# Full four-layer GNN stack kernel: sparse edge-list first layer with scatter to a dense gate matrix, a dense fallback arm, then one propagation and two attention layers

A Trainium2 kernel in Tile, reviewed for correctness before it was run.

## The reference

~~~python
import numpy as np
import jax
import jax.numpy as jnp
def _softmax(x, axis=-1):
    return jax.nn.softmax(x, axis=axis)
def _gelu(x):
    return jax.nn.gelu(x, approximate=True)
def _silu(x):
    return jax.nn.silu(x)
def _sigmoid(x):
    return jax.nn.sigmoid(x)
def _layernorm(x, axis=-1, eps=1e-5):
    m = jnp.mean(x, axis=axis, keepdims=True)
    v = jnp.var(x, axis=axis, keepdims=True)
    return (x - m) / jnp.sqrt(v + eps)
def _scatter_add(tgt, idx, src, axis=0):
    return tgt.at[idx].add(src)
def _segment_sum(src, seg, n):
    return jax.ops.segment_sum(src, seg, n)
kernel_name = 'mk_adj_seq_d4_adj_256_2b3c46'
def setup_inputs(seed: int = 0):
    np.random.seed(seed)
    _w = jnp.asarray
    def _rec_inputs():
        import jax
        import jax.numpy as jnp
        _gk = jax.random.key(seed)
        x = -9.806e-05 + 1 * jax.random.normal(jax.random.fold_in(_gk, 1), (16, 1024, 256), jnp.float32)
        _a = jax.random.bernoulli(jax.random.fold_in(_gk, 2), 0.0078125, (1024, 1024))
        _a = jnp.logical_or(_a, jnp.swapaxes(_a, -1, -2))
        _a = jnp.logical_or(_a, jnp.eye(1024, dtype=bool))
        _af = _a.astype(jnp.float32)
        _af = _af * jax.random.uniform(jax.random.fold_in(_gk, 3), (1024, 1024), jnp.float32, 0.05, 0.189921)
        adj = _af
        return x, adj
    x, adj = _rec_inputs()
    def _L0_gnn_setup():
        import jax, jax.numpy as jnp
        import numpy as np
        B, C, D = (16, 128, 256)
        key = jax.random.key(seed)
        ks = jax.random.split(key, 12)
        s = 0.05
        return {'h_t': jax.random.normal(ks[0], (B, C, D), jnp.float32), 'A_a': jax.random.normal(ks[1], (C, C), jnp.float32) * s, 'A_m': jax.random.normal(ks[2], (C, C), jnp.float32) * s, 'W1': jax.random.normal(ks[3], (2 * D, D), jnp.float32) * s, 'b1': jax.random.normal(ks[4], (D,), jnp.float32) * s, 'W2': jax.random.normal(ks[5], (D, 1), jnp.float32) * s, 'b2': jax.random.normal(ks[6], (1,), jnp.float32) * s, 'Wa': jax.random.normal(ks[7], (D, D), jnp.float32) * s, 'ba': jax.random.normal(ks[8], (D,), jnp.float32) * s, 'Wm': jax.random.normal(ks[9], (D, D), jnp.float32) * s, 'bm': jax.random.normal(ks[10], (D,), jnp.float32) * s, 'beta1': jnp.float32(1.0), 'beta2': jnp.float32(1.0), 'beta3': jnp.float32(1.0)}
    _L0_gnn_all = _L0_gnn_setup()
    _L0_gnn_in = {k: v for k, v in _L0_gnn_all.items() if k in ('W1', 'b1', 'W2', 'b2', 'Wa', 'ba', 'Wm', 'bm', 'beta1', 'beta2', 'beta3', )}
    del _L0_gnn_all
    def _L1_gnn_setup():
        import jax, jax.numpy as jnp
        import numpy as np
        B, K, D = (32768, 16, 256)
        key = jax.random.key(seed)
        k1, k2, k3, k4 = jax.random.split(key, 4)
        z = jax.random.normal(k1, (B, K, D), dtype=jnp.float32)
        A = jax.random.uniform(k2, (K, K), dtype=jnp.float32)
        W = jax.random.normal(k3, (D, D), dtype=jnp.float32) * (1.0 / np.sqrt(D))
        b = jax.random.normal(k4, (D,), dtype=jnp.float32) * 0.01
        return {'z': z, 'A': A, 'W': W, 'b': b}
    _L1_gnn_all = _L1_gnn_setup()
    _L1_gnn_in = {k: v for k, v in _L1_gnn_all.items() if k in ('W', 'b', )}
    del _L1_gnn_all
    def _L2_gnn_setup():
        import jax, jax.numpy as jnp
        import numpy as np
        B, N, D_IN, D_OUT = (4, 4096, 256, 256)
        key = jax.random.key(seed)
        k1, k2, k3, k4, k5 = jax.random.split(key, 5)
        return {'data': jax.random.normal(k1, (B, N, D_IN), dtype=jnp.float32), 'bias1': jax.random.normal(k2, (N, N), dtype=jnp.float32), 'W1': jax.random.normal(k3, (D_OUT, D_IN), dtype=jnp.float32) * (1.0 / np.sqrt(D_IN)), 'W2': jax.random.normal(k4, (D_OUT,), dtype=jnp.float32) * (1.0 / np.sqrt(D_OUT)), 'b2': jax.random.normal(k5, (1,), dtype=jnp.float32) * 0.01, 'bias2': jnp.zeros((D_OUT,), dtype=jnp.float32)}
    _L2_gnn_all = _L2_gnn_setup()
    _L2_gnn_in = {k: v for k, v in _L2_gnn_all.items() if k in ('W1', 'W2', 'b2', 'bias2', )}
    del _L2_gnn_all
    def _L3_gnn_setup():
        import jax, jax.numpy as jnp
        import numpy as np
        B, N, D_IN, D_OUT = (4, 4096, 256, 256)
        key = jax.random.key(seed)
        k1, k2, k3, k4, k5 = jax.random.split(key, 5)
        return {'data': jax.random.normal(k1, (B, N, D_IN), dtype=jnp.float32), 'bias1': jax.random.normal(k2, (N, N), dtype=jnp.float32), 'W1': jax.random.normal(k3, (D_OUT, D_IN), dtype=jnp.float32) * (1.0 / np.sqrt(D_IN)), 'W2': jax.random.normal(k4, (D_OUT,), dtype=jnp.float32) * (1.0 / np.sqrt(D_OUT)), 'b2': jax.random.normal(k5, (1,), dtype=jnp.float32) * 0.01, 'bias2': jnp.zeros((D_OUT,), dtype=jnp.float32)}
    _L3_gnn_all = _L3_gnn_setup()
    _L3_gnn_in = {k: v for k, v in _L3_gnn_all.items() if k in ('W1', 'W2', 'b2', 'bias2', )}
    del _L3_gnn_all
    return {
        "x": x,
        "adj": adj,
        "L0_gnn_W1": _L0_gnn_in["W1"],
        "L0_gnn_b1": _L0_gnn_in["b1"],
        "L0_gnn_W2": _L0_gnn_in["W2"],
        "L0_gnn_b2": _L0_gnn_in["b2"],
        "L0_gnn_Wa": _L0_gnn_in["Wa"],
        "L0_gnn_ba": _L0_gnn_in["ba"],
        "L0_gnn_Wm": _L0_gnn_in["Wm"],
        "L0_gnn_bm": _L0_gnn_in["bm"],
        "L0_gnn_beta1": _L0_gnn_in["beta1"],
        "L0_gnn_beta2": _L0_gnn_in["beta2"],
        "L0_gnn_beta3": _L0_gnn_in["beta3"],
        "L1_gnn_W": _L1_gnn_in["W"],
        "L1_gnn_b": _L1_gnn_in["b"],
        "L2_gnn_W1": _L2_gnn_in["W1"],
        "L2_gnn_W2": _L2_gnn_in["W2"],
        "L2_gnn_b2": _L2_gnn_in["b2"],
        "L2_gnn_bias2": _L2_gnn_in["bias2"],
        "L3_gnn_W1": _L3_gnn_in["W1"],
        "L3_gnn_W2": _L3_gnn_in["W2"],
        "L3_gnn_b2": _L3_gnn_in["b2"],
        "L3_gnn_bias2": _L3_gnn_in["bias2"],
    }
def reference(x, adj, L0_gnn_W1, L0_gnn_b1, L0_gnn_W2, L0_gnn_b2, L0_gnn_Wa, L0_gnn_ba, L0_gnn_Wm, L0_gnn_bm, L0_gnn_beta1, L0_gnn_beta2, L0_gnn_beta3, L1_gnn_W, L1_gnn_b, L2_gnn_W1, L2_gnn_W2, L2_gnn_b2, L2_gnn_bias2, L3_gnn_W1, L3_gnn_W2, L3_gnn_b2, L3_gnn_bias2):
    import jax
    import jax.numpy as jnp
    def _L0_gnn_ref(h_t, A_a, A_m, W1, b1, W2, b2, Wa, ba, Wm, bm, beta1, beta2, beta3):
        import jax, jax.numpy as jnp
        import numpy as np
        B, C, D = (16, 128, 256)
        d = h_t.shape[-1]
        pre_u = jnp.einsum('bud,dk->buk', h_t, W1[:d])
        pre_v = jnp.einsum('bvd,dk->bvk', h_t, W1[d:])
        hidden = jax.nn.relu(pre_u[:, :, None, :] + pre_v[:, None, :, :] + b1)
        S = jax.nn.sigmoid(jnp.einsum('buvk,ko->buvo', hidden, W2)[..., 0] + b2[0])
        a_t = jnp.einsum('buv,bud->bvd', S * A_a, h_t)
        m_t = jnp.einsum('uv,bud->bvd', A_m, h_t) * h_t
        z_t = beta1 * h_t + beta2 * (jnp.einsum('bvd,de->bve', a_t, Wa) + ba) + beta3 * (jnp.einsum('bvd,de->bve', m_t, Wm) + bm)
        return z_t
    def _L1_gnn_ref(z, A, W, b):
        import jax, jax.numpy as jnp
        import numpy as np
        B, K, D = (32768, 16, 256)
        msg = jnp.einsum('ij,bjd->bid', A, z)
        msg = jnp.einsum('bid,ed->bie', msg, W) + b
        return z + jax.nn.relu(msg)
    def _L2_gnn_ref(data, bias1, W1, W2, b2, bias2):
        import jax, jax.numpy as jnp
        import numpy as np
        B, N, D_IN, D_OUT = (4, 4096, 256, 256)
        feats = jnp.einsum('bni,oi->bno', data, W1)
        f1 = jnp.einsum('bno,o->bn', feats, W2) + b2[0]
        logits = f1[:, :, None] + f1[:, None, :]
        coefs = jax.nn.softmax(jax.nn.leaky_relu(logits) + bias1, axis=-1)
        vals = jnp.einsum('bij,bjo->bio', coefs, feats)
        return vals + bias2 + data
    def _L3_gnn_ref(data, bias1, W1, W2, b2, bias2):
        import jax, jax.numpy as jnp
        import numpy as np
        B, N, D_IN, D_OUT = (4, 4096, 256, 256)
        feats = jnp.einsum('bni,oi->bno', data, W1)
        f1 = jnp.einsum('bno,o->bn', feats, W2) + b2[0]
        logits = f1[:, :, None] + f1[:, None, :]
        coefs = jax.nn.softmax(jax.nn.leaky_relu(logits) + bias1, axis=-1)
        vals = jnp.einsum('bij,bjo->bio', coefs, feats)
        return vals + bias2 + data
    x = _L0_gnn_ref(x, adj, adj, L0_gnn_W1, L0_gnn_b1, L0_gnn_W2, L0_gnn_b2, L0_gnn_Wa, L0_gnn_ba, L0_gnn_Wm, L0_gnn_bm, L0_gnn_beta1, L0_gnn_beta2, L0_gnn_beta3)
    x = _L1_gnn_ref(x, adj, L1_gnn_W, L1_gnn_b)
    x = _L2_gnn_ref(x, adj, L2_gnn_W1, L2_gnn_W2, L2_gnn_b2, L2_gnn_bias2)
    x = _L3_gnn_ref(x, adj, L3_gnn_W1, L3_gnn_W2, L3_gnn_b2, L3_gnn_bias2)
    return x
~~~

## The kernel

A first version; none has passed the check yet.

The kernel evaluates the first layer's pairwise gate only where `adj` is nonzero. It extracts up to 32 neighbours per row, packs slots 16 to 31 into a compact table of quads, gathers node projections, scores them, and scatters the gates into a zeroed dense matrix that matmuls then consume. A runtime flag selects a dense all-pairs arm when the lists do not fit. Batches run in groups, so that scoring and projection of later groups overlap the matmul layers of the current one.

~~~python
from contextlib import ExitStack
import concourse.bass as bass
import concourse.tile as tile
from concourse import mybir
from concourse._compat import with_exitstack
from concourse.expressions import smin
from concourse.masks import make_identity
F32 = mybir.dt.float32
I32 = mybir.dt.int32
U32 = mybir.dt.uint32
AF = mybir.ActivationFunctionType
ALU = mybir.AluOpType
AX = mybir.AxisListType
P = 128
GROUPS = (2, 2, 4, 4, 4)
SLOTS = 32
FIRST = 16
EXTRA = SLOTS - FIRST
QUAD = 4
NG = EXTRA // QUAD
XT = 6
ZW = 2048
def bcast_rows(a: bass.AP, n: int) -> bass.AP:
    return bass.AP(tensor=a.tensor, offset=a.offset, ap=[[0, P], [1, n]])
def after(tc, ins, others, kind, why):
    dep = mybir.DependencyInfo(kind, mybir.DependencyReason.DATA)
    for o in others:
        tc.add_manual_dep(ins.ins, o.ins.name, dep, reason=why)
class Scatters:
    def __init__(self, tc, key):
        self.tc, self.key, self.all, self.ended = tc, key, [], None
    def add(self, ins):
        tc = self.tc
        tc.declare_no_dep(ins.ins, group=self.key, reason="distinct rows")
        tc.add_to_no_dep_group(self.key, ins.ins)
        if self.all:
            after(tc, ins, self.all[:1], mybir.DependencyClass.NoSync, "behind the first scatter")
        self.all.append(ins)
    def before(self, reader):
        after(self.tc, reader, self.all, mybir.DependencyClass.Sync, "reads what was scattered")
@with_exitstack
def gnn_stack_kernel(
    ctx: ExitStack,
    tc: tile.TileContext,
    x: bass.AP,
    adj: bass.AP,
    g0_W1: bass.AP,
    g0_b1: bass.AP,
    g0_W2: bass.AP,
    g0_b2: bass.AP,
    g0_Wa: bass.AP,
    g0_ba: bass.AP,
    g0_Wm: bass.AP,
    g0_bm: bass.AP,
    g0_beta1: bass.AP,
    g0_beta2: bass.AP,
    g0_beta3: bass.AP,
    g1_W: bass.AP,
    g1_b: bass.AP,
    g2_W1: bass.AP,
    g2_W2: bass.AP,
    g2_b2: bass.AP,
    g2_bias2: bass.AP,
    g3_W1: bass.AP,
    g3_W2: bass.AP,
    g3_b2: bass.AP,
    g3_bias2: bass.AP,
    out: bass.AP,
):
    nc = tc.nc
    B, N, D = x.shape
    NT = N // P
    DH = D // P
    HN = 512
    NV = N // HN
    HT = HN // P
    const = ctx.enter_context(tc.tile_pool(name="const", bufs=1))
    dram = ctx.enter_context(tc.tile_pool(name="dram", bufs=1, space=bass.MemoryType.DRAM))
    psum = ctx.enter_context(tc.tile_pool(name="psum", bufs=6, space=bass.MemoryType.PSUM))
    small = ctx.enter_context(tc.tile_pool(name="small", bufs=4))
    def bank():
        return psum.tile([P, HN], F32, tag="bank", name="bank")
    turn = [0]
    def evacuate(dst, src):
        turn[0] += 1
        if turn[0] % 2:
            nc.vector.tensor_copy(dst, src)
        else:
            nc.scalar.activation(dst, src, AF.Copy)
    adj_sb = const.tile([P, NT, N], F32, name="adj_sb")
    adj_v = adj.rearrange("(t p) v -> p t v", p=P)
    for t in range(NT):
        nc.sync.dma_start(adj_sb[:, t, :], adj_v[:, t, :])
    w1 = const.tile([P, DH, 2, D], F32, name="w1")
    for s in range(2):
        nc.scalar.dma_start(w1[:, :, s, :], g0_W1[s * D : (s + 1) * D].rearrange("(c p) k -> p c k", p=P))
    wa = const.tile([P, DH, D], F32, name="wa")
    nc.scalar.dma_start(wa, g0_Wa.rearrange("(c p) k -> p c k", p=P))
    wm = const.tile([P, DH, D], F32, name="wm")
    nc.scalar.dma_start(wm, g0_Wm.rearrange("(c p) k -> p c k", p=P))
    ident = const.tile([P, P], F32, name="ident")
    make_identity(nc, ident)
    def column(a, name):
        t = const.tile([P, DH], F32, name=name)
        nc.scalar.dma_start(t, a.rearrange("(h p) -> p h", p=P))
        return t
    def everywhere(a, n, name):
        t = const.tile([P, n], F32, name=name)
        nc.scalar.dma_start(t, bcast_rows(a, n))
        return t
    b1r = everywhere(g0_b1, D, "b1r")
    w2r = everywhere(g0_W2.rearrange("d o -> (d o)"), D, "w2r")
    b1c = column(g0_b1, "b1c")
    w2c = column(g0_W2.rearrange("d o -> (d o)"), "w2c")
    bac = column(g0_ba, "bac")
    bmc = column(g0_bm, "bmc")
    l1b = column(g1_b, "l1b")
    b2s = everywhere(g0_b2, 1, "b2s")
    beta1 = everywhere(g0_beta1, 1, "beta1")
    beta2 = everywhere(g0_beta2, 1, "beta2")
    beta3 = everywhere(g0_beta3, 1, "beta3")
    nb2 = const.tile([P, 1], F32, name="nb2")
    nc.vector.tensor_scalar(nb2, b2s, -1.0, None, ALU.mult)
    nc.vector.tensor_scalar(wa, wa, beta2, None, ALU.mult)
    nc.vector.tensor_scalar(wm, wm, beta3, None, ALU.mult)
    zbias = const.tile([P, DH], F32, name="zbias")
    nc.vector.tensor_scalar(zbias, bac, beta2, None, ALU.mult)
    nc.vector.scalar_tensor_tensor(zbias, bmc, beta3, zbias, ALU.mult, ALU.add)
    def transpose_weight(dst, src):
        ps = bank()
        for dh in range(DH):
            for eh in range(DH):
                at = (dh * DH + eh) * P
                nc.tensor.transpose(ps[:, at : at + P], src[:, eh, dh * P : (dh + 1) * P], ident)
        nc.scalar.activation(dst, ps.rearrange("p (h d) -> p h d", h=DH), AF.Copy)
    def gat_weights(prep, W1, W2, b2, bias2, name):
        nat = load_natural(prep, W1)
        w2 = column(W2, f"{name}_w2")
        wT = const.tile([P, DH, D + 1], F32, name=f"{name}_wT")
        transpose_weight(wT[:, :, :D], nat)
        ps = bank()
        for dh in range(DH):
            for oh in range(DH):
                nc.tensor.matmul(
                    ps[:, dh : dh + 1], nat[:, oh, dh * P : (dh + 1) * P], w2[:, oh : oh + 1],
                    start=oh == 0, stop=oh == DH - 1,
                )
        nc.vector.tensor_copy(wT[:, :, D], ps[:, :DH])
        rows = const.tile([P, DH, P], F32, name=f"{name}_rows")
        for dh in range(DH):
            nc.vector.tensor_copy(rows[:, dh, :], wT[:, dh, D : D + 1].to_broadcast([P, P]))
        return wT, rows, everywhere(b2, 1, f"{name}_b2"), column(bias2, f"{name}_bias2c")
    def load_natural(prep, a):
        t = prep.tile([P, DH, D], F32, tag="nat", name="nat")
        nc.scalar.dma_start(t, a.rearrange("(c p) k -> p c k", p=P))
        return t
    hT_d = dram.tile([B, P, DH * N], F32, name="hT_d")
    adjT_d = dram.tile([NT, P, N], F32, name="adjT_d")
    pre = []
    first = 0
    for g, gb in enumerate(GROUPS):
        u_d = dram.tile([N, gb * D], F32, name=f"u{g}_d")
        v_d = dram.tile([N, gb * D], F32, name=f"v{g}_d")
        pre.append((first, gb, u_d, v_d))
        first += gb
    assert first == B
    DUMP = N * N
    dense = {}
    for gb in sorted(set(GROUPS)):
        n = min(2, GROUPS.count(gb))
        dense[gb] = [dram.tile([DUMP + P, gb], F32, name=f"dense{gb}_{i}_d") for i in range(n)]
    TABLE = NG * NT * P
    WORDS = 16
    extra_d = dram.tile([TABLE + P, WORDS], F32, name="extra_d")
    slot_v = const.tile([P, NT, SLOTS], U32, name="slot_v")
    slot_a = const.tile([P, NT, SLOTS], F32, name="slot_a")
    slot_at = const.tile([P, NT, SLOTS], U32, name="slot_at")
    x_node = const.tile([P, XT, 1 + QUAD], U32, name="x_node")
    x_at = const.tile([P, XT, QUAD], U32, name="x_at")
    x_a = const.tile([P, XT, QUAD], F32, name="x_a")
    def load_h(pool, b):
        h = pool.tile([P, NT, D], F32, tag="wide", name="h")
        nc.sync.dma_start(h, x[b].rearrange("(t p) d -> p t d", p=P))
        return h
    def before_edges(pool, g, bl):
        b0, gb, u_d, v_d = pre[g]
        b = b0 + bl
        h = load_h(pool, b)
        hT = pool.tile([P, DH * N], F32, tag="wide", name="hT").rearrange("p (h n) -> p h n", h=DH)
        for v in range(NV):
            for dh in range(DH):
                ps = bank()
                for c in range(HT):
                    t = v * HT + c
                    nc.tensor.transpose(ps[:, c * P : (c + 1) * P], h[:, t, dh * P : (dh + 1) * P], ident)
                evacuate(hT[:, dh, v * HN : (v + 1) * HN], ps)
            yield
        nc.sync.dma_start(hT_d[b], hT.rearrange("p h n -> p (h n)"))
        for half in range(NV):
            st = pool.tile([P, HT, 2, D], F32, tag="wide", name="st")
            for c in range(HT):
                t = half * HT + c
                ps = bank()
                for dh in range(DH):
                    nc.tensor.matmul(
                        ps, hT[:, dh, t * P : (t + 1) * P], w1[:, dh, :, :].rearrange("p s k -> p (s k)"),
                        start=dh == 0, stop=dh == DH - 1,
                    )
                nc.vector.tensor_tensor(st[:, c, 0, :], ps[:, :D], b1r, ALU.add)
                nc.scalar.activation(st[:, c, 1, :], ps[:, D:], AF.Copy)
                yield
            for side, d in ((0, u_d), (1, v_d)):
                view = d.rearrange("(t p) (c k) -> p t c k", p=P, c=gb)
                nc.sync.dma_start(view[:, half * HT : (half + 1) * HT, bl, :], st[:, :, side, :])
    with tc.tile_pool(name="prep", bufs=2) as prep, tc.tile_pool(name="prep1", bufs=1) as prep1:
        ones = prep1.tile([P, P], F32, name="ones")
        nc.gpsimd.memset(ones, 1.0)
        below = prep1.tile([P, P], F32, name="below")
        nc.gpsimd.affine_select(
            out=below, in_=ones, pattern=[[1, P]], compare_op=ALU.is_gt, fill=0.0, base=0, channel_multiplier=-1,
        )
        node = prep1.tile([P, NT], F32, name="node")
        nc.gpsimd.iota(node, pattern=[[P, NT]], base=0, channel_multiplier=1, allow_small_or_imprecise_dtypes=True)
        node_row = prep1.tile([P, NT], F32, name="node_row")
        nc.vector.tensor_scalar(node_row, node, float(N), None, ALU.mult)
        spare = prep1.tile([P, 1], F32, name="spare")
        nc.gpsimd.iota(spare, pattern=[[0, 1]], base=0, channel_multiplier=1, allow_small_or_imprecise_dtypes=True)
        spare_row = prep1.tile([P, 1], F32, name="spare_row")
        nc.vector.tensor_scalar(spare_row, spare, float(TABLE), None, ALU.add)
        empty = prep1.tile([P, XT, WORDS], F32, name="empty")
        nc.gpsimd.memset(empty, 0.0)
        for q in range(QUAD):
            for i in range(XT):
                nc.vector.tensor_scalar(
                    empty[:, i, 1 + 2 * QUAD + q : 2 + 2 * QUAD + q], spare, float(DUMP), None, ALU.add
                )
        nc.sync.dma_start(extra_d[: XT * P].rearrange("(i p) w -> p i w", p=P), empty)
        zero = prep1.tile([P, 2048], F32, name="zero")
        nc.gpsimd.memset(zero, 0.0)
        for gb in sorted(dense):
            for d in dense[gb]:
                flat = d[:DUMP].rearrange("(c p r) b -> c p (r b)", p=P, r=2048 // gb)
                for c in range(flat.shape[0]):
                    nc.scalar.dma_start(flat[c], zero)
        l1wT = const.tile([P, DH, D], F32, name="l1wT")
        transpose_weight(l1wT, load_natural(prep, g1_W))
        gat2 = gat_weights(prep, g2_W1, g2_W2, g2_b2, g2_bias2, "g2")
        gat3 = gat_weights(prep, g3_W1, g3_W2, g3_b2, g3_bias2, "g3")
        def transposed_adj():
            for jt in range(NT):
                st = prep.tile([P, N], F32, tag="adjT", name="adjT")
                for v in range(NV):
                    ps = bank()
                    for c in range(HT):
                        it = v * HT + c
                        nc.tensor.transpose(ps[:, c * P : (c + 1) * P], adj_sb[:, it, jt * P : (jt + 1) * P], ident)
                    nc.scalar.activation(st[:, v * HN : (v + 1) * HN], ps, AF.Copy)
                nc.sync.dma_start(adjT_d[jt], st)
                yield
        there = prep1.tile([P, NT], F32, name="there")
        def edges():
            for t in range(NT):
                row = adj_sb[:, t, :]
                left = prep.tile([P, N], F32, tag="left", name="left")
                nc.vector.tensor_scalar(
                    left, row, 0.0, 0.0, ALU.not_equal, ALU.add, accum_out=there[:, t : t + 1]
                )
                src = row
                for r in range(SLOTS // 8):
                    s = slice(8 * r, 8 * r + 8)
                    nc.vector.max(out=slot_a[:, t, s], in_=src)
                    nc.vector.max_index(slot_v[:, t, s], slot_a[:, t, s], src)
                    if r < SLOTS // 8 - 1:
                        nc.vector.match_replace(
                            out=left, in_to_replace=slot_a[:, t, s], in_values=src, imm_value=-1.0
                        )
                        src = left
                nc.vector.tensor_scalar(
                    slot_at[:, t, :], slot_v[:, t, :], node_row[:, t : t + 1], None, ALU.add
                )
                yield
        with tc.tile_pool(name="early", bufs=5) as early:
            work = [before_edges(early, 0, bl) for bl in range(GROUPS[0])]
            work += [transposed_adj()]
            work += [before_edges(early, 1, bl) for bl in range(GROUPS[1])]
            for _ in edges():
                for _ in range(6):
                    while work and next(work[0], 0) == 0:
                        work.pop(0)
            for w in work:
                for _ in w:
                    pass
        full = prep1.tile([P, NG, NT], F32, name="full")
        for q in range(NG):
            nc.vector.tensor_scalar(full[:, q, :], slot_a[:, :, FIRST + QUAD * q], 0.0, None, ALU.is_gt)
        flags = full.rearrange("p g t -> p (g t)")
        NF = NG * NT
        ps = bank()
        nc.tensor.matmul(ps[:, :NF], below, flags, start=True, stop=True)
        ps2 = bank()
        nc.tensor.matmul(ps2[:, :NF], ones, flags, start=True, stop=True)
        total = prep1.tile([P, NF], F32, name="total")
        nc.vector.tensor_copy(total, ps2[:, :NF])
        run = total
        step = 1
        while step < NF:
            nxt = prep1.tile([P, NF], F32, name=f"run{step}")
            nc.vector.tensor_copy(nxt[:, :step], run[:, :step])
            nc.vector.tensor_tensor(nxt[:, step:], run[:, step:], run[:, : NF - step], ALU.add)
            run = nxt
            step *= 2
        to = prep1.tile([P, NF], F32, name="to")
        nc.vector.tensor_tensor(to, run, total, ALU.subtract)
        nc.vector.tensor_tensor(to, to, ps[:, :NF], ALU.add)
        nc.vector.tensor_scalar(to, to, spare_row, None, ALU.subtract)
        nc.vector.tensor_tensor(to, to, flags, ALU.mult)
        to_u = prep1.tile([P, NF], U32, name="to_u")
        nc.vector.tensor_scalar(to_u, to, spare_row, None, ALU.add)
        rows = prep1.tile([P, NG, NT, WORDS], F32, name="xrows")
        nc.gpsimd.memset(rows, 0.0)
        for q in range(NG):
            s = slice(FIRST + QUAD * q, FIRST + QUAD * (q + 1))
            nc.vector.tensor_copy(rows[:, q, :, 0], node)
            nc.vector.tensor_copy(rows[:, q, :, 1 : 1 + QUAD], slot_v[:, :, s])
            nc.vector.tensor_copy(rows[:, q, :, 1 + QUAD : 1 + 2 * QUAD], slot_a[:, :, s])
            nc.vector.tensor_copy(rows[:, q, :, 1 + 2 * QUAD : 1 + 3 * QUAD], slot_at[:, :, s])
        put = Scatters(tc, "extra rows")
        for q in range(NG):
            for t in range(NT):
                k = q * NT + t
                put.add(nc.gpsimd.indirect_dma_start(
                    out=extra_d[:], out_offset=bass.IndirectOffsetOnAxis(ap=to_u[:, k : k + 1], axis=0),
                    in_=rows[:, q, t, :], in_offset=None,
                ))
        got = prep1.tile([P, XT, WORDS], F32, name="got")
        put.before(nc.sync.dma_start(got, extra_d[: XT * P].rearrange("(i p) w -> p i w", p=P)))
        nc.vector.tensor_copy(x_node, got[:, :, : 1 + QUAD])
        nc.vector.tensor_copy(x_a, got[:, :, 1 + QUAD : 1 + 2 * QUAD])
        nc.vector.tensor_copy(x_at, got[:, :, 1 + 2 * QUAD : 1 + 3 * QUAD])
        held = prep1.tile([P, NT, SLOTS], F32, name="held")
        nc.vector.tensor_scalar(held, slot_a, 0.0, None, ALU.is_gt)
        counts = prep1.tile([P, 2], F32, name="counts")
        nc.vector.tensor_reduce(counts[:, 0:1], held, AX.XY, ALU.add)
        nc.vector.tensor_reduce(counts[:, 1:2], there, AX.X, ALU.add)
        missed = prep1.tile([P, 1], F32, name="missed")
        nc.vector.tensor_tensor(missed, counts[:, 0:1], counts[:, 1:2], ALU.not_equal)
        ps3 = bank()
        nc.tensor.matmul(ps3[:, :1], ones, missed, start=True, stop=True)
        fits = prep1.tile([P, 1], F32, name="fits")
        nc.vector.tensor_scalar(fits, run[:, NF - 1 : NF], float(XT * P), None, ALU.is_le)
        ok = const.tile([P, 1], I32, name="ok")
        nc.vector.scalar_tensor_tensor(ok, ps3[:, :1], 0.0, fits, ALU.is_equal, ALU.mult)
    listed = nc.values_load(ok[0:1, 0:1], min_val=0, max_val=1)
    def layers(pools, b, edge_sums, h, hT):
        wide, row, part = pools
        def wtile(name):
            return wide.tile([P, DH * N], F32, tag="wide", name=name)
        def feat_major(name):
            return wtile(name).rearrange("p (h n) -> p h n", h=DH)
        def node_major(name):
            return wtile(name).rearrange("p (t d) -> p t d", t=NT)
        mT = feat_major("mT")
        for dh in range(DH):
            for v in range(NV):
                cols = slice(v * HN, (v + 1) * HN)
                ps = bank()
                for ut in range(NT):
                    nc.tensor.matmul(
                        ps, h[:, ut, dh * P : (dh + 1) * P], adj_sb[:, ut, cols],
                        start=ut == 0, stop=ut == NT - 1,
                    )
                nc.vector.tensor_tensor(mT[:, dh, cols], ps, hT[:, dh, cols], ALU.mult)
                yield
        for dh in range(DH):
            nc.scalar.activation(hT[:, dh, :], hT[:, dh, :], AF.Identity, bias=zbias[:, dh : dh + 1], scale=beta1)
        aT = feat_major("aT")
        yield from edge_sums(h, aT)
        zT = feat_major("zT")
        for v in range(NV):
            cols = slice(v * HN, (v + 1) * HN)
            for eh in range(DH):
                ps = bank()
                for i, (w, src) in enumerate(((wm, mT), (wa, aT))):
                    for dh in range(DH):
                        nc.tensor.matmul(
                            ps, w[:, dh, eh * P : (eh + 1) * P], src[:, dh, cols],
                            start=i == 0 and dh == 0, stop=i == 1 and dh == DH - 1,
                        )
                nc.vector.tensor_tensor(zT[:, eh, cols], ps, hT[:, eh, cols], ALU.add)
                yield
        y = node_major("y")
        for jt in range(NT):
            ps = bank()
            for dh in range(DH):
                nc.tensor.matmul(
                    ps[:, :D], zT[:, dh, jt * P : (jt + 1) * P], l1wT[:, dh, :],
                    start=dh == 0, stop=dh == DH - 1,
                )
            evacuate(y[:, jt, :], ps[:, :D])
            if jt % 2:
                yield
        x1T = feat_major("x1T")
        for v in range(NV):
            cols = slice(v * HN, (v + 1) * HN)
            sums = [bank() for _ in range(DH)]
            for jt in range(NT):
                a = part.tile([P, HN], F32, tag="part", name="adjT_in")
                nc.sync.dma_start(a, adjT_d[jt][:, cols])
                for eh in range(DH):
                    nc.tensor.matmul(
                        sums[eh], y[:, jt, eh * P : (eh + 1) * P], a, start=jt == 0, stop=jt == NT - 1,
                    )
                if jt % 4 == 3:
                    yield
            for eh in range(DH):
                nc.scalar.activation(x1T[:, eh, cols], sums[eh], AF.Relu, bias=l1b[:, eh : eh + 1])
                nc.vector.tensor_tensor(x1T[:, eh, cols], x1T[:, eh, cols], zT[:, eh, cols], ALU.add)
            yield
        def gat(xT, weights, name, emit):
            wT, rows, b2, bias2 = weights
            frow = row.tile([P, N], F32, tag="row", name="frow")
            for v in range(NV):
                ps = bank()
                for dh in range(DH):
                    nc.tensor.matmul(
                        ps, rows[:, dh, :], xT[:, dh, v * HN : (v + 1) * HN],
                        start=dh == 0, stop=dh == DH - 1,
                    )
                nc.vector.tensor_scalar(frow[:, v * HN : (v + 1) * HN], ps, b2, None, ALU.add)
            fcol = small.tile([P, NT], F32, name="fcol")
            feats = node_major("feats")
            for jt in range(NT):
                ps = bank()
                for dh in range(DH):
                    nc.tensor.matmul(
                        ps[:, : D + 1], xT[:, dh, jt * P : (jt + 1) * P], wT[:, dh, :],
                        start=dh == 0, stop=dh == DH - 1,
                    )
                nc.scalar.activation(feats[:, jt, :], ps[:, :D], AF.Copy)
                nc.vector.tensor_scalar(fcol[:, jt : jt + 1], ps[:, D : D + 1], b2, None, ALU.add)
                if jt % 2:
                    yield
            o = feat_major(name)
            for v in range(NV):
                cols = slice(v * HN, (v + 1) * HN)
                eT = [wtile("eT").rearrange("p (t n) -> p t n", n=HN) for _ in range(2)]
                total = small.tile([P, HT], F32, name="total")
                for c in range(HT):
                    it = v * HT + c
                    t = row.tile([P, N], F32, tag="row", name="t")
                    nc.scalar.activation(t, frow, AF.Identity, bias=fcol[:, it : it + 1])
                    nc.vector.scalar_tensor_tensor(t, t, 0.01, t, ALU.mult, ALU.max)
                    low = small.tile([P, 1], F32, name="low")
                    nc.vector.tensor_tensor_reduce(
                        out=t, in0=t, in1=adj_sb[:, it, :], scale=-1.0, scalar=3.0e38,
                        op0=ALU.add, op1=ALU.min, accum_out=low,
                    )
                    nc.scalar.activation(
                        t, t, AF.Exp, bias=low, scale=-1.0, accum_out=total[:, c : c + 1]
                    )
                    yield
                    for q in range(2):
                        ps = bank()
                        for k in range(HT):
                            at = (q * HT + k) * P
                            nc.tensor.transpose(ps[:, k * P : (k + 1) * P], t[:, at : at + P], ident)
                        evacuate(eT[q][:, :, c * P : (c + 1) * P], ps.rearrange("p (t n) -> p t n", n=P))
                share = small.tile([P, HT], F32, name="share")
                nc.vector.reciprocal(share, total)
                ps = bank()
                for c in range(HT):
                    nc.tensor.transpose(
                        ps[:, c * P : (c + 1) * P], share[:, c : c + 1].to_broadcast([P, P]), ident
                    )
                shares = part.tile([P, HN], F32, tag="part", name="shares")
                nc.scalar.activation(shares, ps, AF.Copy)
                for dh in range(DH):
                    ps = bank()
                    for jt in range(NT):
                        nc.tensor.matmul(
                            ps, feats[:, jt, dh * P : (dh + 1) * P], eT[jt // HT][:, jt % HT, :],
                            start=jt == 0, stop=jt == NT - 1,
                        )
                    nc.vector.tensor_tensor(o[:, dh, cols], ps, shares, ALU.mult)
                    nc.vector.scalar_tensor_tensor(
                        o[:, dh, cols], o[:, dh, cols], bias2[:, dh : dh + 1], xT[:, dh, cols], ALU.add, ALU.add
                    )
                    yield
                emit(v, o)
            return o
        x2T = yield from gat(x1T, gat2, "x2T", lambda v, o: None)
        def store(v, o):
            back = wtile("back").rearrange("p (t d) -> p t d", d=D)
            for c in range(HT):
                it = v * HT + c
                ps = bank()
                for dh in range(DH):
                    nc.tensor.transpose(ps[:, dh * P : (dh + 1) * P], o[:, dh, it * P : (it + 1) * P], ident)
                evacuate(back[:, c, :], ps[:, :D])
            nc.sync.dma_start(
                out[b, v * HN : (v + 1) * HN].rearrange("(t p) d -> p t d", p=P), back[:, :HT, :]
            )
        yield from gat(x2T, gat3, "x3T", store)
    def load_batch(wide, b):
        h = load_h(wide, b)
        hT = wide.tile([P, DH * N], F32, tag="wide", name="hT").rearrange("p (h n) -> p h n", h=DH)
        nc.sync.dma_start(hT.rearrange("p h n -> p (h n)"), hT_d[b])
        return h, hT
    with tc.If(listed > 0) as arm:
        with ExitStack() as stack:
            wide = stack.enter_context(tc.tile_pool(name="wide", bufs=11))
            row = stack.enter_context(tc.tile_pool(name="row", bufs=6))
            part = stack.enter_context(tc.tile_pool(name="part", bufs=4))
            zs = stack.enter_context(tc.tile_pool(name="zs", bufs=2))
            pools = (wide, row, part)
            put = {}
            def scores(g):
                b0, gb, u_d, v_d = pre[g]
                turns = [k for k, s in enumerate(GROUPS[:g]) if s == gb]
                d = dense[gb][len(turns) % len(dense[gb])]
                mine = put[g] = Scatters(tc, f"scores {g}")
                W = gb * D
                ns = ZW // W
                n_sums = 0
                for t in range(NT + XT):
                    u = zs.tile([P, W], F32, tag="u", name="u")
                    if t < NT:
                        nc.sync.dma_start(u, u_d[t * P : (t + 1) * P, :])
                        slots, nodes, at, av = FIRST, slot_v[:, t, :], slot_at[:, t, :], slot_a[:, t, :]
                    else:
                        i = t - NT
                        nc.gpsimd.indirect_dma_start(
                            out=u, out_offset=None, in_=u_d[:],
                            in_offset=bass.IndirectOffsetOnAxis(ap=x_node[:, i, 0:1], axis=0),
                        )
                        slots, nodes, at, av = QUAD, x_node[:, i, 1:], x_at[:, i, :], x_a[:, i, :]
                    s = small.tile([P, FIRST, gb], F32, tag=f"s{gb}", name="s")
                    for lo in range(0, slots, ns):
                        z = zs.tile([P, ns, W], F32, tag="z", name="z")
                        for k in range(ns):
                            nc.gpsimd.indirect_dma_start(
                                out=z[:, k, :], out_offset=None, in_=v_d[:],
                                in_offset=bass.IndirectOffsetOnAxis(ap=nodes[:, lo + k : lo + k + 1], axis=0),
                            )
                        nc.vector.tensor_tensor(z, z, u[:, None, :].to_broadcast([P, ns, W]), ALU.add)
                        zk = z.rearrange("p s (c k) -> p (s c) k", k=D)
                        nc.vector.scalar_tensor_tensor(
                            zk, zk, 0.0, w2r[:, None, :].to_broadcast([P, ns * gb, D]), ALU.max, ALU.mult
                        )
                        sums = s[:, lo : lo + ns, :].rearrange("p s c -> p (s c)")
                        n_sums += 1
                        if n_sums % 4 == 0:
                            nc.vector.tensor_reduce(sums, zk, AX.X, ALU.add)
                        else:
                            for k in range(ns * gb):
                                nc.scalar.activation(
                                    zk[:, k, :], zk[:, k, :], AF.Copy, accum_out=sums[:, k : k + 1]
                                )
                        yield
                    sv = s[:, :slots, :].rearrange("p s c -> p (s c)")
                    nc.scalar.activation(sv, sv, AF.Exp, bias=nb2, scale=-1.0)
                    nc.vector.tensor_scalar(sv, sv, 1.0, None, ALU.add)
                    nc.vector.reciprocal(sv, sv)
                    gt = small.tile([P, FIRST, gb], F32, tag=f"g{gb}", name="gt")
                    nc.vector.tensor_tensor(
                        gt[:, :slots, :], s[:, :slots, :],
                        av[:, :slots].unsqueeze(2).to_broadcast([P, slots, gb]), ALU.mult,
                    )
                    for k in range(slots):
                        mine.add(nc.gpsimd.indirect_dma_start(
                            out=d[:], out_offset=bass.IndirectOffsetOnAxis(ap=at[:, k : k + 1], axis=0),
                            in_=gt[:, k, :], in_offset=None,
                        ))
            def sums_from(g, bl):
                b0, gb, _, _ = pre[g]
                turns = [k for k, s in enumerate(GROUPS[:g]) if s == gb]
                d = dense[gb][len(turns) % len(dense[gb])]
                view = d[:DUMP].rearrange("(t p v) b -> t p v b", p=P, v=N)
                def edge_sums(h, aT):
                    for v in range(NV):
                        acc = [bank() for _ in range(DH)]
                        for ut in range(NT):
                            gd = wide.tile([P, HN, gb], F32, tag="wide", name="gd")
                            put[g].before(nc.sync.dma_start(gd, view[ut][:, v * HN : (v + 1) * HN, :]))
                            for dh in range(DH):
                                nc.tensor.matmul(
                                    acc[dh], h[:, ut, dh * P : (dh + 1) * P], gd[:, :, bl],
                                    start=ut == 0, stop=ut == NT - 1,
                                )
                            if ut % 4 == 3:
                                yield
                        for dh in range(DH):
                            nc.scalar.activation(aT[:, dh, v * HN : (v + 1) * HN], acc[dh], AF.Copy)
                return edge_sums
            def group_layers(g):
                b0, gb, _, _ = pre[g]
                for bl in range(gb):
                    h, hT = load_batch(wide, b0 + bl)
                    yield from layers(pools, b0 + bl, sums_from(g, bl), h, hT)
            def ahead(g):
                if g + 1 < len(GROUPS):
                    yield from scores(g + 1)
                if g + 2 < len(GROUPS):
                    for bl in range(GROUPS[g + 2]):
                        yield from before_edges(wide, g + 2, bl)
            def shuffled(main, n_main, side, n_side):
                done = 0
                for i, _ in enumerate(main):
                    want = min(n_side, (i + 1) * n_side // n_main)
                    while done < want:
                        if next(side, 0) == 0:
                            pass
                        done += 1
                for _ in side:
                    pass
            for _ in scores(0):
                pass
            for g, gb in enumerate(GROUPS):
                nxt = GROUPS[g + 1] if g + 1 < len(GROUPS) else 0
                n_side = (NT * FIRST + XT * QUAD) * nxt * D // ZW if nxt else 0
                n_side += 10 * GROUPS[g + 2] if g + 2 < len(GROUPS) else 0
                shuffled(group_layers(g), 66 * gb, ahead(g), n_side)
    with arm.Else():
        with ExitStack() as stack:
            wide = stack.enter_context(tc.tile_pool(name="dwide", bufs=10))
            row = stack.enter_context(tc.tile_pool(name="drow", bufs=6))
            hid_pool = stack.enter_context(tc.tile_pool(name="dhid", bufs=8))
            part = stack.enter_context(tc.tile_pool(name="dpart", bufs=4))
            own = stack.enter_context(tc.tile_pool(name="dstrip", bufs=1))
            psum_s = stack.enter_context(tc.tile_pool(name="dpsum", bufs=1, space=bass.MemoryType.PSUM))
            Q = 32
            NQ = P // Q
            strip = own.tile([P, DH, 2 * Q - 1], F32, name="strip")
            nc.vector.memset(strip, 0.0)
            for kh in range(DH):
                nc.vector.tensor_copy(strip[:, kh, Q - 1 : Q], w2c[:, kh : kh + 1])
            def every_pair(hT):
                preU = wide.tile([P, DH * N], F32, tag="wide", name="preU").rearrange("p (h n) -> p h n", h=DH)
                preV = wide.tile([P, DH * N], F32, tag="wide", name="preV").rearrange("p (h n) -> p h n", h=DH)
                for kh in range(DH):
                    for v in range(NV):
                        cols = slice(v * HN, (v + 1) * HN)
                        for side, dst in ((0, preU), (1, preV)):
                            ps = bank()
                            for dh in range(DH):
                                nc.tensor.matmul(
                                    ps, w1[:, dh, side, kh * P : (kh + 1) * P], hT[:, dh, cols],
                                    start=dh == 0, stop=dh == DH - 1,
                                )
                            if side:
                                nc.vector.tensor_copy(dst[:, kh, cols], ps)
                            else:
                                nc.scalar.activation(dst[:, kh, cols], ps, AF.Identity, bias=b1c[:, kh : kh + 1])
                def edge_sums(h, aT):
                    acc = {}
                    n_relu = 0
                    for ut in range(NT):
                        s = psum_s.tile([P, NV, HN], F32, name="s")
                        for r in range(Q):
                            for kh in range(DH):
                                hid = []
                                for j in range(NQ):
                                    u = ut * P + j * Q + r
                                    t = hid_pool.tile([P, N], F32, tag="hid", name="hid")
                                    if n_relu % 8 in (1, 4, 6):
                                        nc.scalar.activation(t, preV[:, kh, :], AF.Relu, bias=preU[:, kh, u : u + 1])
                                    else:
                                        nc.vector.tensor_scalar(
                                            t, preV[:, kh, :], preU[:, kh, u : u + 1], 0.0, ALU.add, ALU.max
                                        )
                                    n_relu += 1
                                    hid.append(t)
                                for v in range(NV):
                                    for j in range(NQ):
                                        nc.tensor.matmul(
                                            s[j * Q : (j + 1) * Q, v, :],
                                            strip[:, kh, Q - 1 - r : 2 * Q - 1 - r],
                                            hid[j][:, v * HN : (v + 1) * HN],
                                            start=r == 0 and kh == 0, stop=r == Q - 1 and kh == DH - 1,
                                            tile_position=(0, j * Q),
                                        )
                        g = row.tile([P, N], F32, tag="row", name="g")
                        nc.scalar.activation(g, s.rearrange("p v n -> p (v n)"), AF.Sigmoid, bias=b2s)
                        nc.vector.tensor_tensor(g, g, adj_sb[:, ut, :], ALU.mult)
                        for dh in range(DH):
                            for v in range(NV):
                                if ut == 0:
                                    acc[dh, v] = bank()
                                nc.tensor.matmul(
                                    acc[dh, v], h[:, ut, dh * P : (dh + 1) * P], g[:, v * HN : (v + 1) * HN],
                                    start=ut == 0, stop=ut == NT - 1,
                                )
                        yield
                    for dh in range(DH):
                        for v in range(NV):
                            evacuate(aT[:, dh, v * HN : (v + 1) * HN], acc[dh, v])
                return edge_sums
            with tc.For_i(0, B, 1) as b:
                h = load_h(wide, b)
                hT = wide.tile([P, DH * N], F32, tag="wide", name="hT").rearrange("p (h n) -> p h n", h=DH)
                for dh in range(DH):
                    for v in range(NV):
                        ps = bank()
                        for c in range(HT):
                            t = v * HT + c
                            nc.tensor.transpose(ps[:, c * P : (c + 1) * P], h[:, t, dh * P : (dh + 1) * P], ident)
                        evacuate(hT[:, dh, v * HN : (v + 1) * HN], ps)
                for _ in layers((wide, row, part), b, every_pair(hT), h, hT):
                    pass
_INS = [
    "x", "adj",
    "L0_gnn_W1", "L0_gnn_b1", "L0_gnn_W2", "L0_gnn_b2", "L0_gnn_Wa", "L0_gnn_ba", "L0_gnn_Wm", "L0_gnn_bm",
    "L0_gnn_beta1", "L0_gnn_beta2", "L0_gnn_beta3",
    "L1_gnn_W", "L1_gnn_b",
    "L2_gnn_W1", "L2_gnn_W2", "L2_gnn_b2", "L2_gnn_bias2",
    "L3_gnn_W1", "L3_gnn_W2", "L3_gnn_b2", "L3_gnn_bias2",
]
def kernel(**inputs):
    import numpy as _np
    import concourse.bacc as _bacc
    import concourse.tile as _tile
    from concourse import mybir as _mybir
    from concourse.bass_utils import run_bass_kernel_spmd as _run
    nc = _bacc.Bacc("TRN2", target_bir_lowering=False, num_devices=1)
    arrays, args = {}, []
    for name in _INS:
        a = _np.ascontiguousarray(inputs[name])
        arrays[f"in_{name}_dram"] = a
        args.append(nc.dram_tensor(f"in_{name}_dram", a.shape, _mybir.dt.from_np(a.dtype), kind="ExternalInput").ap())
    shape = tuple(_np.shape(inputs["x"]))
    args.append(nc.dram_tensor("out_0_dram", shape, F32, kind="ExternalOutput").ap())
    with _tile.TileContext(nc) as tc:
        gnn_stack_kernel(tc, *args)
    r = _run(nc, [arrays], core_ids=[0])
    return r.results[0]["out_0_dram"]
~~~

## The check

The check is the build for the chip, then a run in the instruction-level simulator with its race detector on. The run must end, and the outputs must be finite and agree with the reference within bounds. The ways it can end:

A. it passes
B. a data race: two accesses to the same memory (SBUF, PSUM or DRAM) that nothing orders, a PSUM bank conflict among them
C. a semaphore race: a wait that different increments can meet, or an increment or clear that is not ordered with a wait and can change what the wait sees
D. deadlock or hang: instructions wait on each other for ever, whether the build finds the cycle, the simulator stops, or the run times out
E. NaN or inf turns up in an output or on the way
F. wrong values: finite, but they differ from the reference by more than the check allows
G. a read of memory that was never written or still holds another tile's data, or an access out of bounds
H. the build refuses the kernel: no space, an operand or instruction that the hardware rules do not allow, or a check of the builder such as low-precision accumulation
I. the chip stops the program with an error

## The review, before the run

**Scatters into DRAM (least trusted).** `Scatters.add` removes the ordering between scatters of a group with `declare_no_dep(..., reason="distinct rows")`.
- Ordering against earlier accesses holds. The first scatter waits for the zero fill, or for the earlier group's `gd` reads. The others carry a NoSync edge to it and issue later on the same Pool queue.
- Ordering against readers holds. `put.before` adds a Sync edge from all 32 table scatters, or all 152 score scatters, to each reader.
- "Distinct rows" is exact for real rows but not for the spare ones. Every unflagged partition writes `TABLE + p`, so most of the 32 table scatters share those rows. Empty quads all write `DUMP + p`.
- Nothing reads the spare rows: `got` takes `extra_d[: XT * P]` and `gd` takes `d[:DUMP]`. Values are therefore safe.
- The Trainium skill, "DMA: Bandwidth & Descriptors", says sharing a queue does not order DMA writes. A detector that resolves real addresses and ignores the declared group would report a write-write race here.

**Reuse of `dense`.** Groups 2, 3 and 4 use dense4[0], [1], [0]. `scores(4)` is traced in `ahead(3)`, after all of `group_layers(2)`. Positions are the same for every group, so one zero fill suffices.

**Slots, counted as tiles live in code order.**
- `wide` has 11 slots. Edge sums hold h, hT, mT, aT and gd (5); attention holds xT, feats, o and two eT (5). The side `before_edges` adds at most 3.
- `bank` has 6. The main path holds 2 accumulators across yields, and the side path holds none at a yield.
- The dense arm holds 4 `acc` banks of 6, plus 2 banks in `dpsum`: 8 in total.
- `zs`, `row`, `part`, `small`, `early` and `prep` stay below their counts.

**SBUF.** `const` is about 54.4 KiB and `small` 3.5 KiB. The listed arm is 88 + 24 + 8 + 24 = 144 KiB, about 202 KiB in all. The dense arm is about 202.4 KiB. The Trainium skill, "SBUF — State Buffer", gives about 208 KiB usable.

**PSUM.** `ps` is read by VectorE and ScalarE in `before_edges` and in the `feats` loop. The framework serialises same-bank pairs of two engines within a tile. Accumulation groups open together sit in different banks or, in the dense arm, in different quadrants. Packed transposes accumulate nothing.

**Edge lists.** Slots come out in descending order, so `slot_a[:, :, FIRST + QUAD * q] > 0` tests for a nonempty quad. Zero slots scatter zero onto non-edges. `slot_at` stays below 2^20 and `DUMP + 127` below 2^24, so both are exact in fp32. The strict-lower prefix plus the running totals gives unique table rows.

**Capacity.** Mean degree is about 17, so roughly 760 quads are expected against 768. A row above degree 32 is possible. Either overflow clears `ok` and takes the dense arm, whose `strip` window puts w2 in column r. That arm is slower but correct.

**Uninitialised reads.** All of `d[:DUMP]` is zeroed, and the first 768 table rows are prefilled by `empty`. `s` and `gt` are read only up to `slots`, and `back` only up to `HT`. `ascontiguousarray` turns the scalar betas into shape (1,).

**Layer algebra.** `mT` reads `hT` before it is rescaled in place. `adjT_d`, `l1wT`, `eT` and the share broadcast have the right orientation. b2 enters both `frow` and `fcol`. With t negated, `low` is minus the row maximum, so exp is at most 1. Any row constant would cancel in the division.

**Yield counts.** `n_side` gives 38 for two batches and 76 for four, matching the trips in `scores`. Leftovers are drained, so `put[g]` is complete before its readers are traced.

**Build.** `tensor_tensor_reduce` with min, `Copy` with `accum_out`, and `tile_position` on fp32 are unusual, but nothing shown forbids them.

The spare-row overlap is the one suspicion that no line closes. It is confined to rows never read and to a declared group.

A 0.47, B 0.26, C 0.02, D 0.05, E 0.02, F 0.06, G 0.03, H 0.08, I 0.01

Forecast: A

## The result

The version failed with a data race.

~~~text
RaceCondition: Single-core race (core 0)
WRITE(extra_d_132) without proper synchronization with prior op WRITE(extra_d_132) that updates DMASW0_49 to 16, but this WRITE only waited on DMASW0_49 >= 0. Both are SDMA packets (numbered per (queue, engine) ring, over the whole run, in the order their producers registered them): prior is packet #0 on SWDGE queue 0 (qPoolDynamic) engine 0; current is packet #1 on SWDGE queue 0 (qPoolDynamic) engine 0: same ring (engine 0), but no packet from #0 up to (not including) #1 carries DMB or WB, and a bit on the later packet itself orders nothing before it. Remedy: DMB or WB on the earlier packet ( [cut]
Prior Instruction I-869 :  PL DMACopy wait:S[DVE_49]>=223 out=[dt.float32@extra_d_132_set:[[16, 4224], [1, 16]]] in=[dt.float32@xrows_849_set:[[512, 128], [1, 16]], dt.uint32@to_u_847_set:[[32, 128], [1, 1]], R[Pool_last_index_867]] queue=qPoolDynamic mode=Copy oob_is_err=True cce_op=AluOpType.bypass single_packet=False ant_dge_precooked=False  update:S[DMASW0_49]+=16
Current Instruction I-872 :  PL DMACopy out=[dt.float32@extra_d_132_set:[[16, 4224], [1, 16]]] in=[dt.float32@xrows_849_set+16:[[512, 128], [1, 16]], dt.uint32@to_u_847_set+1:[[32, 128], [1, 1]], R[Pool_last_index_870]] queue=qPoolDynamic mode=Copy oob_is_err=True cce_op=AluOpType.bypass single_packet=False ant_dge_precooked=False  update:S[DMASW1_49]+=16
~~~

## The repair

A later version passed the same check. Against the failing version:

~~~diff
--- before.py
+++ after.py
@@ -168,10 +168,10 @@
     dense = {}
     for gb in sorted(set(GROUPS)):
         n = min(2, GROUPS.count(gb))
-        dense[gb] = [dram.tile([DUMP + P, gb], F32, name=f"dense{gb}_{i}_d") for i in range(n)]
+        dense[gb] = [dram.tile([DUMP + XT * QUAD * P, gb], F32, name=f"dense{gb}_{i}_d") for i in range(n)]
     TABLE = NG * NT * P
     WORDS = 16
-    extra_d = dram.tile([TABLE + P, WORDS], F32, name="extra_d")
+    extra_d = dram.tile([2 * TABLE, WORDS], F32, name="extra_d")
     slot_v = const.tile([P, NT, SLOTS], U32, name="slot_v")
     slot_a = const.tile([P, NT, SLOTS], F32, name="slot_a")
     slot_at = const.tile([P, NT, SLOTS], U32, name="slot_at")
@@ -225,14 +225,16 @@
         nc.vector.tensor_scalar(node_row, node, float(N), None, ALU.mult)
         spare = prep1.tile([P, 1], F32, name="spare")
         nc.gpsimd.iota(spare, pattern=[[0, 1]], base=0, channel_multiplier=1, allow_small_or_imprecise_dtypes=True)
-        spare_row = prep1.tile([P, 1], F32, name="spare_row")
-        nc.vector.tensor_scalar(spare_row, spare, float(TABLE), None, ALU.add)
+        spare_row = prep1.tile([P, NG * NT], F32, name="spare_row")
+        nc.gpsimd.iota(
+            spare_row, pattern=[[P, NG * NT]], base=TABLE, channel_multiplier=1, allow_small_or_imprecise_dtypes=True
+        )
         empty = prep1.tile([P, XT, WORDS], F32, name="empty")
         nc.gpsimd.memset(empty, 0.0)
         for q in range(QUAD):
             for i in range(XT):
                 nc.vector.tensor_scalar(
-                    empty[:, i, 1 + 2 * QUAD + q : 2 + 2 * QUAD + q], spare, float(DUMP), None, ALU.add
+                    empty[:, i, 1 + 2 * QUAD + q : 2 + 2 * QUAD + q], spare, float(DUMP + (i * QUAD + q) * P), None, ALU.add
                 )
         nc.sync.dma_start(extra_d[: XT * P].rearrange("(i p) w -> p i w", p=P), empty)
         zero = prep1.tile([P, 2048], F32, name="zero")
@@ -312,10 +314,10 @@
         to = prep1.tile([P, NF], F32, name="to")
         nc.vector.tensor_tensor(to, run, total, ALU.subtract)
         nc.vector.tensor_tensor(to, to, ps[:, :NF], ALU.add)
-        nc.vector.tensor_scalar(to, to, spare_row, None, ALU.subtract)
+        nc.vector.tensor_tensor(to, to, spare_row, ALU.subtract)
         nc.vector.tensor_tensor(to, to, flags, ALU.mult)
         to_u = prep1.tile([P, NF], U32, name="to_u")
-        nc.vector.tensor_scalar(to_u, to, spare_row, None, ALU.add)
+        nc.vector.tensor_tensor(to_u, to, spare_row, ALU.add)
         rows = prep1.tile([P, NG, NT, WORDS], F32, name="xrows")
         nc.gpsimd.memset(rows, 0.0)
         for q in range(NG):
~~~

## Which parts matter

Each of these was run through the same check:

- only the part of the repair at lines 228 to 229 (from `spare_row = prep1.tile([P, 1], F32, name="spare_row")`) of the failing version: was refused by the build ("AssertionError: tensor_scalar scalar1 must be a scalar (free_size=1), got 32 /   line 735, in kernel: gnn_stack_kernel(tc, *args) /   line 317, in gnn_stack_kernel: nc.vector.tensor_scalar(to, to, spare_row, None, ALU.subtract)")
- only the part of the repair at lines 315 to 318 (from `nc.vector.tensor_scalar(to, to, spare_row, None, ALU.subtract)`) of the failing version: was refused by the build ("AssertionError: tensor_tensor free size mismatch: AP[0] has 32 elements per partition, AP[2] has 1 elements per partition /   line 733, in kernel: gnn_stack_kernel(tc, *args) /   line 315, in gnn_stack_kernel: nc.vector.tensor_tensor(to, to, spare_row, ALU.subtract)")
- the repair without its part at lines 228 to 229 (from `spare_row = prep1.tile([P, 1], F32, name="spare_row")`) of the failing version: was refused by the build ("AssertionError: tensor_tensor free size mismatch: AP[0] has 32 elements per partition, AP[2] has 1 elements per partition /   line 733, in kernel: gnn_stack_kernel(tc, *args) /   line 315, in gnn_stack_kernel: nc.vector.tensor_tensor(to, to, spare_row, ALU.subtract)")
- the repair without its part at lines 235 to 235 (from `empty[:, i, 1 + 2 * QUAD + q : 2 + 2 * QUAD + q], spare, float(DUMP), `) of the failing version: failed with a data race ("RaceCondition: Single-core race (core 0) / WRITE(dense2_0_d_128) without proper synchronization with prior op WRITE(dense2_0_d_128) that updates DMASW0_49 to 704, but this WRITE only waited on DMASW0_49 >= 688. Both are SDMA packets (numbered per (queue, engine) ring, over the whole run, in the order their producers registered them): prior is packet #344 on SWDGE queue 0 (qPoolDynamic) engine 8; current is packet #345 on SWDGE queue 0 (qPoolDynamic) engine 8: same ring (engine 8), but no packet from #344 up to (not including) #345 carries DMB or WB, and ")
- the repair without its part at lines 315 to 318 (from `nc.vector.tensor_scalar(to, to, spare_row, None, ALU.subtract)`) of the failing version: was refused by the build ("AssertionError: tensor_scalar scalar1 must be a scalar (free_size=1), got 32 /   line 735, in kernel: gnn_stack_kernel(tc, *args) /   line 317, in gnn_stack_kernel: nc.vector.tensor_scalar(to, to, spare_row, None, ALU.subtract)")
- only the part of the repair at lines 171 to 174 (from `dense[gb] = [dram.tile([DUMP + P, gb], F32, name=f"dense{gb}_{i}_d") f`) of the failing version: failed with a data race, as before

## Why

**The fault.** `Scatters.add` takes the waits between the scatters of a group away with `declare_no_dep(ins.ins, group=self.key, reason="distinct rows")`. The only edge it puts back is a NoSync edge to the first scatter, which fixes issue order and not completion. The stated reason is false for the spare rows.

In the table scatters the index is `(to - spare_row) * flags + spare_row`, where `spare_row` is `[P, 1]` and holds `TABLE + p`. A partition therefore gives the same row, 4096 + p, in each of the 32 scatters for which its quad is empty.

**The message.** The prior write takes its indices from `to_u_847_set` column 0 and its data from `xrows_849_set` at offset 0. The current write uses column 1 and offset 16. With `k = q * NT + t` and `WORDS = 16`, these are q = 0, t = 0 and q = 0, t = 1.

Their flag is `slot_a[:, t, 16] > 0`, which means a degree of at least 17. The mean degree is about 17, so each tile leaves about half of its partitions unflagged, and about a quarter of the 128 partitions are unflagged in both. Those partitions write the same row twice.

The prior scatter raises `DMASW0_49` to 16, and the current one waits for 0. Both are on one SWDGE ring, and no packet from the prior one up to the current one carries DMB or WB. Which shared row was met first is not shown.

**The second instance.** `empty` stores `DUMP + p` for all `XT` tiles and all four `q`. One table row left empty is enough: its four scatters into `dense` all carry the same address. The repair without line 235 fails with a race between two writes of `dense2_0_d_128`, so this overlap is real and independent of the first. Only the listed arm scatters into that tensor, so that arm was the one running.

**The repair.** Three changes belong to the table.
- `spare_row` becomes `[P, NG * NT]`, filled by `iota` with base `TABLE` and a step of `P` per column. Scatter k then has its own 128 rows.
- The two `tensor_scalar` operations become `tensor_tensor`, since `spare_row` is no longer a per-partition scalar. The builds that had one half without the other were refused, so these two are one change.
- `extra_d` grows to `2 * TABLE` = 8192 rows, because the largest index is now 8191.

For the gates, `float(DUMP + (i * QUAD + q) * P)` gives each of a group's 24 scatters from the table its own 128 spare rows, and the spare rows of each `dense` tensor go from 128 to `XT * QUAD * P` = 3072. Enlarging both tensors alone still races, since no index changes. Leaving out only the enlargement was not run; by arithmetic the indices would pass the end, and the scatter is printed with `oob_is_err=True`.

Every line of the repair serves one of the two overlaps. It adds no wait and no exemption. It makes the declared reason true, so it removes the overlapping writes themselves.

**What the checker judged.** The scatters still name `extra_d[:]` as a whole and the declaration is unchanged, yet the repaired version passes. This supports reading the detector as comparing the rows actually addressed, and the declaration as removing waits without exempting the accesses. A version that keeps shared spare rows and orders the scatters was not run.

## On a chip

By the code, no wrong output would be expected on a chip from this overlap: `got` reads only `extra_d[: XT * P]`, `gd` reads only `d[:DUMP]`, and the colliding rows lie beyond both. The overlap itself is real, since the Trainium skill, "DMA: Bandwidth & Descriptors", says two DMAs through one engine are not ordered in their writes, so which data stays in a spare row is undetermined. No chip run is shown.

## The review in hindsight

The review named the cause and both places, then chose A. It states that "'Distinct rows' is exact for real rows but not for the spare ones", and that unflagged partitions share `TABLE + p` and empty quads share `DUMP + p`. The runs confirm both.

The step that went wrong is the last one: "It is confined to rows never read and to a declared group." Choosing A on that ground leaned on two things that were not checked. The first is that a write-write overlap which nobody reads does not count. "Values are therefore safe" answers the comparison with the reference, while the check also runs a race detector. The second is that `declare_no_dep` exempts the accesses from that detector. In the code it is a statement to the scheduler that drops the wait, and nothing shown says that the detector honours it.

The review had already said that most of the table scatters share spare rows, and that a detector that resolves real addresses and ignores the declared group would report it. What remained open was whether the detector honours the declaration, and nothing shown said that it does. With slot 16 filled in about half of the rows, t = 0 and t = 1 of q = 0 almost surely share spare rows, so the very first pair collides. With the overlap that likely and the exemption unsupported, the suspicion "that no line closes" made B the better forecast.

## What to carry to other kernels

Where a declaration removes the ordering between indirect writes, work out every index they can carry, the spare and dump rows for masked lanes included, and check them across all DMAs of the group and not only within one. Rows that nobody reads keep the values right, but two unordered writes to them are still a race to the detector. Giving each scatter its own spare block cured it here; every table that feeds such indices needs the same check, since curing one overlap left the other to fail.
